# A change to a kernel

A Trainium2 kernel in raw Bass for eight cores. Each change is traced through the code before it is run; then its result is given, and at the end why.

## The inputs

From the reference program:

~~~python
kernel_name = 'mk_recurrent_d1_jaxref_2048_8c30a0'
def setup_inputs(seed: int = 0):
    np.random.seed(seed)
    _w = jnp.asarray
    def _L0_attn_setup():
        import jax, jax.numpy as jnp
        import numpy as np
        B, S, H, D = (2, 4096, 16, 128)
        HID = H * D
        C = 128
        EPS = 1e-06
        key = jax.random.key(seed)
        ks = jax.random.split(key, 9)
        sc = 0.02
        w = lambda k: jax.random.normal(k, (HID, HID), jnp.float32) * sc
        return {'x': jax.random.normal(ks[0], (B, S, HID), jnp.float32), 'Wq': w(ks[1]), 'bq': jnp.zeros((HID,), jnp.float32), 'Wk': w(ks[2]), 'bk': jnp.zeros((HID,), jnp.float32), 'Wv': w(ks[3]), 'bv': jnp.zeros((HID,), jnp.float32), 'Wo': w(ks[4]), 'bo': jnp.zeros((HID,), jnp.float32)}
    _L0_attn_in = _L0_attn_setup()
    def _L0_ffn_setup():
        import jax, jax.numpy as jnp
        import numpy as np
        EPS = 1e-05
        key = jax.random.key(seed)
        k1, k2 = jax.random.split(key)
        B, S, D_IN, D_OUT = (8, 2048, 2048, 2048)
        x = jax.random.normal(k1, (B, S, D_IN), dtype=jnp.float32)
        W = jax.random.normal(k2, (D_IN, D_OUT), dtype=jnp.float32)
        ln_w = jnp.ones((D_IN,), dtype=jnp.float32)
        ln_b = jnp.zeros((D_IN,), dtype=jnp.float32)
        return {'x': x, 'W': W, 'ln_w': ln_w, 'ln_b': ln_b}
    _L0_ffn_in = _L0_ffn_setup()
    _d = {
        "L0_attn_x": _L0_attn_in["x"],
        "L0_attn_Wq": _L0_attn_in["Wq"],
        "L0_attn_bq": _L0_attn_in["bq"],
        "L0_attn_Wk": _L0_attn_in["Wk"],
        "L0_attn_bk": _L0_attn_in["bk"],
        "L0_attn_Wv": _L0_attn_in["Wv"],
        "L0_attn_bv": _L0_attn_in["bv"],
        "L0_attn_Wo": _L0_attn_in["Wo"],
        "L0_attn_bo": _L0_attn_in["bo"],
        "L0_ffn_W": _L0_ffn_in["W"],
        "L0_ffn_ln_w": _L0_ffn_in["ln_w"],
        "L0_ffn_ln_b": _L0_ffn_in["ln_b"],
    }
    _x0 = _d["L0_attn_x"]
    _d["L0_attn_x"] = jax.random.normal(jax.random.fold_in(jax.random.key(seed), 1), (8, 4096, 2048), dtype=_x0.dtype)
    del _x0
    return _d
~~~

## The kernel

This version passes the check below. Parts that the changes do not touch are left out, as marked.

~~~python
import numpy as np
import ml_dtypes
from contextlib import ExitStack
import concourse.bass as bass
import concourse.mybir as mybir
from concourse.bass_utils import run_bass_kernel_spmd
F32 = mybir.dt.float32
BF16 = mybir.dt.bfloat16
AF = mybir.ActivationFunctionType
ALU = mybir.AluOpType
AX = mybir.AxisListType.X
S = 4096
D = 2048
H = 16
T = 1024
NP = S // T
NT = D // 128
MT = T // 128
EPS_LN = 1e-5
EPS_AT = 1e-6
N_CORES = 8
NG = 160
QK0 = 32
FO0 = 96
NCHUNK = 20
LAST_SLOT = 68
SCALE_SLOT = 20
def tern_slot(b):
    return 22 + (19 * b) // 4
TERN_AT = {tern_slot(b): b for b in range(16)}
B_AT = {tern_slot(4 * n + 3) + 3: n for n in range(4)}
def abs_step(a):
    return 17 + 2 * a if a < 7 else QK0 + 2 * (a - 7) + 1
ABS_AT = {abs_step(a): a for a in range(16)}
def ln_step(p, m):
    if p == 0:
        return FO0 + 16 * (2 + m // 4) + 1 + 4 * (m % 4)
    return FO0 + 16 * (m // 2) + 8 + 4 * (m % 2)
LN_AT = [{ln_step(p, m): (p + 1) * MT + m for m in range(MT)} if p + 1 < NP else {}
         for p in range(NP)]
def of_fo(i):
    n, m = divmod(i - FO0, 16)
    return n, m % 8, m >= 8
def turn_of_banks():
    turn = []
    for g in range(NP * NG):
        turn.append(("g", g))
        t = g - QK0
        if t == SCALE_SLOT:
            turn.append(("scale", 0))
        if t in B_AT:
            turn.append(("b", B_AT[t]))
    return turn
TURN = turn_of_banks()
PLACE = {what: k for k, what in enumerate(TURN)}
def unit(p, h, s):
    return (p * H + h) * 2 + s
def slot_units(t):
    hh, r = divmod(t, 4)
    def head(h, s):
        return (h, s) if 0 <= h < H else None
    if r == 0:
        return head(hh - 2, 1), head(hh - 1, 0), None
    if r == 1:
        return None, None, head(hh - 1, 0)
    if r == 2:
        return head(hh - 1, 0), head(hh - 1, 1), None
    return None, None, head(hh - 1, 1)
def build_nc():
    nc = bass.Bass("TRN2", target_bir_lowering=False, dynamic_dma_scratch_size=8192)
    x_in = nc.dram_tensor("x", [S, D], F32, kind="ExternalInput")
    y_out = nc.dram_tensor("y", [S, D], F32, kind="ExternalOutput")
    wv_in = nc.dram_tensor("w_v", [4, 128, 8192], F32, kind="ExternalInput")
    wqk_in = nc.dram_tensor("w_qk", [8, 128, 8192], F32, kind="ExternalInput")
    wo_in = nc.dram_tensor("w_o", [4, 128, 8192], F32, kind="ExternalInput")
    wf_in = nc.dram_tensor("w_f", [4, 128, 8192], F32, kind="ExternalInput")
    bq_in = nc.dram_tensor("b_q", [128, NT], F32, kind="ExternalInput")
    bk_in = nc.dram_tensor("b_k", [128, NT], F32, kind="ExternalInput")
    bv_in = nc.dram_tensor("b_v", [1, D], F32, kind="ExternalInput")
    bo_in = nc.dram_tensor("b_o", [1, D], F32, kind="ExternalInput")
    lnw_in = nc.dram_tensor("lnw", [128, NT], F32, kind="ExternalInput")
    lnb_in = nc.dram_tensor("lnb", [128, NT], F32, kind="ExternalInput")
    identb_in = nc.dram_tensor("identb", [128, 128], BF16, kind="ExternalInput")
    maskb_in = nc.dram_tensor("maskb", [128, 128], BF16, kind="ExternalInput")
    wscf = nc.dram_tensor("wscf", [4, 128, 8192], BF16, kind="Internal")
    with ExitStack() as ctx:
        e_ = ctx.enter_context
        def sb(name, shape, dt, cx=None):
            return (cx or ctx).enter_context(nc.sbuf_tensor(name, shape, dt))
# ... lines 90 to 101 left out
        lnw = sb("lnw_s", [128, NT], F32)
        lnb = sb("lnb_s", [128, NT], F32)
# ... lines 104 to 112 left out
        thr = sb("thr", [128, 2], F32)
# ... lines 114 to 116 left out
        with ExitStack() as cx:
# ... lines 118 to 123 left out
                am = [sb(f"am{i}", [128, 512], BF16, cy) for i in range(2)]
                cum = sb("cum", [128, 512], F32, cy)
                prod = sb("prod", [128, 512], BF16, cy)
                rz = sb("rz", [128, 512], F32, cy)
                ch = sb("ch", [128, 384], F32, cy)
                kvb = [sb(f"kvb{i}", [128, 512], BF16, cy) for i in range(2)]
            with ExitStack() as cy:
                xln = [sb(f"xln{i}", [128, D], F32, cy) for i in range(2)]
                xn = [sb(f"xn{i}", [128, D], BF16, cy) for i in range(2)]
                big = [sb(f"big{i}", [128, NT * T], BF16, cy) for i in range(2)]
                with ExitStack() as cz:
                    stg = [sb(f"stg{i}", [128, D], F32, cz) for i in range(2)]
                    tern = [sb(f"tern{i}", [128, D], BF16, cz) for i in range(4)]
                with ExitStack() as cz:
                    wpr = [sb(f"wpr{i}", [128, 2 * D], BF16, cz) for i in range(2)]
                big.append(sb("big2", [128, NT * T], BF16, cy))
                xfirst = xln + stg
        pj = [e_(nc.psum_tensor(f"pj{i}", [128, 512], F32)) for i in range(4)]
        px = [e_(nc.psum_tensor(f"px{i}", [128, 512], F32)) for i in range(2)]
        pa = e_(nc.psum_tensor("pa", [128, 512], F32))
        po = e_(nc.psum_tensor("po", [128, 512], F32))
        pxt = [t.ap().bitcast(BF16) for t in px]
        ptr = pxt + [t.ap().bitcast(BF16) for t in (pa, po)]
        def sem(name):
            return e_(nc.semaphore(name))
        s_id = sem("id")
        s_ini = sem("ini")
        s_w = [[sem(f"w{i}_{j}") for j in range(4)] for i in range(3)]
        s_x = [sem(f"x{i}") for i in range(4)]
        s_xt = [sem(f"xt{i}") for i in range(2)]
        s_xr = [sem(f"xr{i}") for i in range(4)]
        s_ys = [sem(f"ys{i}") for i in range(4)]
        s_br = [sem(f"br{i}") for i in range(2)]
        s_stg = [sem(f"stg{i}") for i in range(2)]
        s_wst = [sem(f"wst{i}") for i in range(2)]
        s_mm = sem("mm")
        s_scl = sem("scl")
        s_tr = sem("tr")
        s_bmm = sem("bmm")
        s_kt = sem("kt")
        s_a = sem("a")
# ... lines 165 to 170 left out
        s_abs = sem("abs")
        s_wp = sem("wp")
# ... lines 173 to 179 left out
        s_pseq = sem("pseq")
        s_acc = sem("acc")
        s_vseq = sem("vseq")
# ... lines 183 to 197 left out
        s_xn = sem("xn")
        s_ter = sem("ter")
        s_wsum = sem("wsum")
        s_thr = sem("thr")
        INI_ALL = 5 * 16
        def xbuf(p):
            return big[(2 * p) % 3]
        def vbuf(p):
            return big[(2 * p + 1) % 3]
        def blocks(ap):
            return ap.rearrange("p (j c) -> p j c", c=128)
        block = e_(nc.Block())
        @block.sync
        def _(sync):
            def load_first(m):
                if m >= 4:
                    sync.wait_ge(s_xn, m - 3)
                sync.dma_start(out=xfirst[m % 4][:, :],
                               in_=x_in[m * 128:(m + 1) * 128, :]
                               ).then_inc(s_x[m % 4], 16)
            def load_x(g):
                if g % MT == 0:
                    sync.wait_ge(s_nrm, g // MT * 32)
                sync.wait_ge(s_xn, g - 1)
                sync.dma_start(out=xln[g % 2][:, :],
                               in_=x_in[g * 128:(g + 1) * 128, :]
                               ).then_inc(s_x[g % 2], 16)
            def transpose_x(g):
                p, m = divmod(g, MT)
                if g == MT:
                    sync.wait_ge(s_wst[0], 8 * 16)
                    sync.wait_ge(s_wst[1], 8 * 16)
                    sync.wait_ge(s_acc, 16)
                if m == 0 and p > 1:
                    sync.wait_ge(s_mm, (p - 1) * NG)
                sync.wait_ge(s_xn, g + 1)
                sync.dma_start_transpose(
                    out=xbuf(p)[:, :].rearrange(
                        "p (i t) -> p i t", t=T)[:, :, m * 128:(m + 1) * 128],
                    in_=xn[g % 2][:, :]).then_inc(s_xt[g % 2], 16)
            def load_bias(p, e):
                k = p * 8 + e
                if 2 <= e < 6:
                    sync.wait_ge(s_vev, p * 32 + (e - 1) * 8)
                elif e >= 6:
                    sync.wait_ge(s_oev, p * 32 + (e - 5) * 8)
                elif p > 0:
                    sync.wait_ge(s_oev, (p - 1) * 32 + (e + 3) * 8)
                src = (bv_in, bo_in)[e // 4]
                n = e % 4
                sync.dma_start(
                    out=brow[k % 2][:, :],
                    in_=src[0:1, n * 512:(n + 1) * 512].broadcast_to([128, 512])
                    ).then_inc(s_br[k % 2], 16)
            def load_piece(a, second):
                n, q = divmod(a, 4)
                k = a + 16 * second
                if second:
                    if a < 2:
                        sync.wait_ge(s_abs, 15 + a)
                    else:
                        sync.wait_ge(s_wst[a % 2], 16 * (a // 2))
                        sync.wait_ge(s_acc, a - 1)
                elif a >= 2:
                    sync.wait_ge(s_abs, a - 1)
                else:
                    sync.wait_ge(s_xn, MT)
                sync.dma_start(out=stg[k % 2][:, :],
                               in_=wf_in[n, :, q * D:(q + 1) * D]
                               ).then_inc(s_stg[k % 2], 16)
            def store_piece(b):
                n, q = divmod(b, 4)
                sync.wait_ge(s_wp, b + 1)
                sync.dma_start(out=wscf[n, :, q * D:(q + 1) * D],
                               in_=wpr[b % 2][:, 0:D]).then_inc(s_wst[b % 2], 16)
            def load_xr(p, n, m):
                k = (p * 4 + n) * 8 + m
                if k >= 4:
                    sync.wait_ge(s_ys[k % 4], 16 * (k // 4))
                g = p * MT + m
                sync.dma_start(out=xy[k % 4][:, :],
                               in_=x_in[g * 128:(g + 1) * 128, n * 512:(n + 1) * 512]
                               ).then_inc(s_xr[k % 4], 16)
            def ternary(i):
                t = i - QK0
                if i in ABS_AT and ABS_AT[i] >= 2:
                    load_piece(ABS_AT[i], 0)
                if i == 15:
                    sync.wait_ge(s_mm, 14)
                    load_piece(0, 0)
                    load_piece(1, 0)
                if t == SCALE_SLOT - 1:
                    load_piece(0, 1)
                    load_piece(1, 1)
                if t - 1 in TERN_AT:
                    store_piece(TERN_AT[t - 1])
                if t - 4 in TERN_AT and TERN_AT[t - 4] + 2 < 16:
                    load_piece(TERN_AT[t - 4] + 2, 1)
            load_first(0)
            load_first(1)
            load_bias(0, 0)
            load_first(2)
            load_first(3)
            load_bias(0, 1)
# ... lines 302 to 326 left out
        def _(gpsimd):
            def load_chunk(c):
                p, ci = divmod(c, NCHUNK)
                sl = c % 3
                if c >= 3:
                    gpsimd.wait_ge(s_mm, 8 * (c - 2))
                if ci < 4:
                    src = wv_in[ci, :, :]
                elif ci < 12:
                    src = wqk_in[ci - 4, :, :]
                elif ci % 2 == 0:
                    n = (ci - 12) // 2
                    src = wscf[n, :, :]
                    if p == 0:
                        gpsimd.wait_ge(s_wst[0], 16 * (2 * n + 2))
                        gpsimd.wait_ge(s_wst[1], 16 * (2 * n + 2))
                else:
                    src = wo_in[(ci - 12) // 2, :, :]
                for j in range(4):
                    gpsimd.dma_start(out=ring[sl][:, j * D:(j + 1) * D],
                                     in_=src[:, j * D:(j + 1) * D]
                                     ).then_inc(s_w[sl][j], 16)
            def store_y(k):
                pn, m = divmod(k, 8)
                p, n = divmod(pn, 4)
                g = p * MT + m
                gpsimd.wait_ge(s_yd, k + 1)
                gpsimd.dma_start(
                    out=y_out[g * 128:(g + 1) * 128, n * 512:(n + 1) * 512],
                    in_=xy[k % 4][:, :]).then_inc(s_ys[k % 4], 16)
            chain = 0
            def chained(i):
                nonlocal chain
                chain += 1
                i.then_inc(s_pseq, 1)
                gpsimd.wait_ge(s_pseq, chain)
            def constants(b):
                n, q = divmod(b, 4)
                acc = c_b[:, n * 512:(n + 1) * 512]
                gpsimd.wait_ge(s_ter, b + 1)
                part = [stg[b % 2][:, 1024 + 512 * i:1536 + 512 * i] for i in range(2)]
                for i in range(4):
                    k = q * 4 + i
                    piece = tern[q][:, i * 512:(i + 1) * 512]
                    if k == 0:
                        chained(gpsimd.tensor_scalar(acc, piece, lnb[:, 0:1], None,
                                                     ALU.mult))
                        continue
                    chained(gpsimd.tensor_scalar(part[i % 2], piece, lnb[:, k:k + 1],
                                                 None, ALU.mult))
                    last = gpsimd.tensor_tensor(acc, acc, part[i % 2], ALU.add)
                    if i < 3:
                        chained(last)
                last.then_inc(s_acc, 1)
                gpsimd.wait_ge(s_acc, b + 1)
            load_chunk(0)
            gpsimd.wait_ge(s_xn, 3)
            load_chunk(1)
            gpsimd.wait_ge(s_mm, 6)
            load_chunk(2)
            gpsimd.wait_ge(s_ini, INI_ALL)
            for p in range(NP):
                for i in range(NG):
                    if p == 0 and i - 1 - QK0 in TERN_AT:
                        constants(TERN_AT[i - 1 - QK0])
                    c = p * NCHUNK + (i + 1) // 8 + 2
                    if i % 8 == 7 and c < NP * NCHUNK:
                        load_chunk(c)
                    k = p * NG + i - 1
                    if k > FO0 and (k % NG == NG - 1 or i - 1 >= FO0):
                        n, m, o = of_fo(k % NG)
# ... lines 398 to 400 left out
            for i in range(4):
                gpsimd.wait_ge(s_ys[i], 16 * (NP * 32 // 4))
        @block.scalar
        def _(scalar):
            chain = 0
            def chained(i):
                nonlocal chain
                chain += 1
                i.then_inc(s_aseq, 1)
                scalar.wait_ge(s_aseq, chain)
            def ln_rs(g):
# ... lines 412 to 422 left out
                scalar.activation(r2[:, r2c:r2c + 1], lst[i][:, 3:4], AF.Exp,
                                  scale=-0.5).then_inc(s_r, 1)
            def evict_qk(p, t):
                h, r = divmod(t, 4)
                j = p * 64 + t
                b = (bq, bk)[r // 2]
                scalar.wait_ge(s_mm, p * NG + QK0 + t + 1)
                bank = pj[PLACE["g", p * NG + QK0 + t] % 4]
                if j >= 2:
# ... lines 432 to 438 left out
            def recip_z(u):
                scalar.wait_ge(s_z, u + 1)
                if u > 0:
                    scalar.wait_ge(s_nrm, u)
                scalar.activation(rz[:, :], px[u % 2][:, :], AF.Ln,
                                  bias=eps_at[:, :]).then_inc(s_lnz, 1)
                scalar.wait_ge(s_lnz, u + 1)
                scalar.activation(rz[:, :], rz[:, :], AF.Exp, scale=-1.0
                                  ).then_inc(s_rz, 1)
            def state_first(u, h):
                if u % 2 == 1:
                    scalar.wait_ge(s_st, u)
                elif u >= 32:
                    scalar.wait_ge(s_st, u - 30)
                if u >= 2:
                    scalar.wait_ge(s_out, u - 1)
                scalar.copy(kvb[u % 2][:, 0:128], state[:, h * 128:(h + 1) * 128]
                            ).then_inc(s_s0, 1)
            def state_rest(u):
                scalar.wait_ge(s_ch, u + 1)
                scalar.copy(kvb[u % 2][:, 128:512], ch[:, :]).then_inc(s_s13, 1)
            def attention(p, t):
                z, a, kv = slot_units(t)
                if z:
                    recip_z(unit(p, *z))
                if a:
                    state_first(unit(p, *a), a[0])
                if kv:
                    state_rest(unit(p, *kv))
            def silu(p, n, m):
                j = (p * 4 + n) * 8 + m
                scalar.wait_ge(s_fev, j + 1)
                if j >= 8:
                    scalar.wait_ge(s_yd, j - 7)
                scalar.activation(sg[m][:, :], tf[j % 2][:, :], AF.Silu
                                  ).then_inc(s_silu, 1)
            def abs_piece(a):
                scalar.wait_ge(s_stg[a % 2], 16 * (a // 2 + 1))
                scalar.activation(stg[a % 2][:, :], stg[a % 2][:, :], AF.Abs,
                                  accum_out=wstat[:, a:a + 1]).then_inc(s_abs, 1)
            def weigh_piece(b):
                q = b % 4
                scalar.wait_ge(s_ter, b + 1)
                for i in range(4):
                    k = q * 4 + i
                    last = scalar.activation(
                        wpr[b % 2][:, i * 512:(i + 1) * 512],
                        tern[q][:, i * 512:(i + 1) * 512], AF.Copy,
                        scale=lnw[:, k:k + 1])
                last.then_inc(s_wp, 1)
            def ternary(i):
                t = i - QK0
                if i in ABS_AT:
                    abs_piece(ABS_AT[i])
                if t - 1 in TERN_AT:
                    weigh_piece(TERN_AT[t - 1])
                if t in B_AT:
                    n = B_AT[t]
                    scalar.wait_ge(s_bmm, n + 1)
                    scalar.copy(c_b[:, n * 512:(n + 1) * 512],
                                pj[PLACE["b", n] % 4][:, :]).then_inc(s_cb, 1)
            def copy_x(m):
                for half in range(2):
                    scalar.wait_ge(s_tr, 2 * m + half + 1)
                    last = scalar.copy(
                        xbuf(0)[:, :].rearrange("p (i t) -> p i t", t=T)[
                            :, half * 8:half * 8 + 8, m * 128:(m + 1) * 128],
                        blocks(ptr[(2 * m + half) % 4][:, :]))
                last.then_inc(s_xc, 1)
            scalar.dma_start(out=identb[:, :], in_=identb_in[:, :]).then_inc(s_id, 16)
            scalar.dma_start(out=maskb[:, :], in_=maskb_in[:, :]).then_inc(s_ini, 16)
            scalar.dma_start(out=bq[:, :], in_=bq_in[:, :]).then_inc(s_ini, 16)
            scalar.dma_start(out=bk[:, :], in_=bk_in[:, :]).then_inc(s_ini, 16)
            scalar.dma_start(out=lnw[:, :], in_=lnw_in[:, :]).then_inc(s_ini, 16)
            scalar.dma_start(out=lnb[:, :], in_=lnb_in[:, :]).then_inc(s_ini, 16)
            scalar.wait_ge(s_vini, 1)
            ln_rs(0)
            ln_rs(1)
            for m in range(MT):
                copy_x(m)
                if m + 2 < MT:
                    ln_rs(m + 2)
            scalar.wait_ge(s_ini, INI_ALL)
            for p in range(NP):
                for i in range(NG):
# ... lines 524 to 537 left out
        def _(vector):
            chain = 0
            def chained(i):
                nonlocal chain
                chain += 1
                i.then_inc(s_vseq, 1)
                vector.wait_ge(s_vseq, chain)
            def ln_stats(g):
                i = g % 2
                if g < MT:
                    xs = xfirst[g % 4]
                    vector.wait_ge(s_x[g % 4], 16 * (g // 4 + 1))
                else:
                    xs = xln[i]
                    vector.wait_ge(s_x[i], 16 * (2 + (g - MT) // 2 + 1))
                for j in range(4):
                    last = vector.bn_stats(bst[i][:, j * 6:(j + 1) * 6],
                                           xs[:, j * 512:(j + 1) * 512])
                chained(last)
                vector.bn_aggr(mv[i][:, :], bst[i][:, :]).then_inc(s_bn, 1)
            def ln_apply(g):
                i = g % 2
                xs = xfirst[g % 4] if g < MT else xln[i]
                vector.wait_ge(s_r, g + 1)
                if 2 <= g < MT + 2:
                    vector.wait_ge(s_tr, 2 * (g - 1))
                elif g >= MT + 2:
                    vector.wait_ge(s_xt[i], 16 * ((g - MT) // 2))
                vector.tensor_scalar(xn[i][:, :], xs[:, :], mv[i][:, 0:1],
                                     lst[i][:, 1:2], ALU.subtract, ALU.mult
                                     ).then_inc(s_xn, 1)
            def evict_v(p, n, m):
                k = p * 8 + n
                vector.wait_ge(s_mm, p * NG + n * 8 + m + 1)
                if m == 0:
                    vector.wait_ge(s_br[k % 2], 16 * (k // 2 + 1))
                c0 = m * D + n * 512
                vector.tensor_tensor(vbuf(p)[:, c0:c0 + 512],
                                     pj[PLACE["g", p * NG + n * 8 + m] % 4][:, :],
                                     brow[k % 2][:, :], ALU.add).then_inc(s_vev, 1)
            def finish_qk(p, t):
                h, r = divmod(t, 4)
# ... lines 580 to 588 left out
                vector.scalar_tensor_tensor(
                    dst[:, s * 512:(s + 1) * 512], ee[j % 2][:, :], 1.0,
                    er[j % 2][:, :], ALU.min, ALU.add).then_inc(s_kq, 1)
            def k_tokens(u):
                vector.wait_ge(s_kt, u + 1)
                if u >= 2:
                    vector.wait_ge(s_kv, u - 1)
                vector.tensor_copy(ktok[u % 2][:, :], pxt[u % 2][:, 0:512]
                                   ).then_inc(s_kft, 1)
            def mask(u):
                vector.wait_ge(s_a, u + 1)
                if u >= 2:
                    vector.wait_ge(s_out, u - 1)
                vector.tensor_tensor(
                    blocks(am[u % 2][:, :]), blocks(pa[:, :]),
                    maskb[:, :].unsqueeze(1).broadcast_to([128, 4, 128]),
                    ALU.mult).then_inc(s_am, 1)
            def sum_k(u, p, h, s):
                k = kh[h % 2][:, s * 512:(s + 1) * 512]
                vector.wait_ge(s_kq, p * 64 + h * 4 + 2 + s + 1)
                if u > 0:
                    vector.wait_ge(s_kc, u)
                vector.tensor_tensor_scan(cum[:, :], k, k, kc[:, h:h + 1],
                                          ALU.add, ALU.bypass).then_inc(s_scan, 1)
            def q_sum_k(u, h, s):
                vector.wait_ge(s_scan, u + 1)
                if u > 0:
                    vector.wait_ge(s_z, u)
                vector.tensor_tensor(prod[:, :], cum[:, :],
                                     qh[h % 2][:, s * 512:(s + 1) * 512], ALU.mult
                                     ).then_inc(s_prod, 1)
                vector.tensor_copy(kc[:, h:h + 1], cum[:, 511:512]).then_inc(s_kc, 1)
            def states(u, h):
# ... lines 622 to 630 left out
                vector.tensor_tensor(ch[:, 256:384], ch[:, 128:256], kv[:, 256:384],
                                     ALU.add).then_inc(s_ch, 1)
                vector.wait_ge(s_ch, u + 1)
                vector.wait_ge(s_s0, u + 1)
                vector.tensor_tensor(st, ch[:, 256:384], kv[:, 384:512], ALU.add
                                     ).then_inc(s_st, 1)
            def normalise(u, p, h, s):
                vector.wait_ge(s_out, u + 1)
                vector.wait_ge(s_rz, u + 1)
                vector.tensor_tensor(
                    bass.AP(vbuf(p), s * 4 * D + h * 128,
                            [[NT * T, 128], [D, 4], [1, 128]]),
                    blocks(po[:, :]), blocks(rz[:, :]), ALU.mult).then_inc(s_nrm, 1)
            def attention(p, t):
                z, a, kv = slot_units(t)
# ... lines 646 to 656 left out
            def threshold():
                vector.wait_ge(s_abs, 16)
                vector.reduce_sum(wsum[:, :], wstat[:, :], axis=AX).then_inc(s_wsum, 1)
            def threshold_out():
                tot = pj[PLACE["scale", 0] % 4]
                vector.wait_ge(s_scl, 1)
                vector.tensor_scalar(thr[:, 0:1], tot[:, 0:1], 0.5 / (D * D), None,
                                     ALU.mult)
                vector.tensor_scalar(thr[:, 1:2], tot[:, 0:1], -0.5 / (D * D), None,
                                     ALU.mult).then_inc(s_thr, 1)
            def ternary(b):
                n, q = divmod(b, 4)
                k = 16 + b
                vector.wait_ge(s_stg[k % 2], 16 * (k // 2 + 1))
                vector.wait_ge(s_thr, 1)
                if n > 0:
                    vector.wait_ge(s_acc, b - 3)
                    vector.wait_ge(s_wp, b - 3)
                chained(vector.tensor_scalar(tern[q][:, :], stg[k % 2][:, :],
                                             thr[:, 1:2], None, ALU.is_lt))
                vector.scalar_tensor_tensor(
                    tern[q][:, :], stg[k % 2][:, :], thr[:, 0:1], tern[q][:, :],
                    ALU.is_gt, ALU.subtract).then_inc(s_ter, 1)
            def evict_f(p, n, m):
                j = (p * 4 + n) * 8 + m
                i = FO0 + n * 16 + m
                vector.wait_ge(s_mm, p * NG + i + 1)
                if j >= 2:
                    vector.wait_ge(s_silu, j - 1)
                if p == 0 and m == 0:
                    vector.wait_ge(s_cb, n + 1)
                r2c = (p % 2) * MT + m
                vector.scalar_tensor_tensor(
                    tf[j % 2][:, :], pj[PLACE["g", p * NG + i] % 4][:, :], r2[:, r2c:r2c + 1],
                    c_b[:, n * 512:(n + 1) * 512], ALU.mult, ALU.add
                    ).then_inc(s_fev, 1)
            def evict_o(p, n, m):
                j = (p * 4 + n) * 8 + m
                i = FO0 + n * 16 + 8 + m
                k = p * 8 + 4 + n
                vector.wait_ge(s_mm, p * NG + i + 1)
                if m == 0:
                    vector.wait_ge(s_br[k % 2], 16 * (k // 2 + 1))
                if j >= 2:
                    vector.wait_ge(s_yd, j - 1)
                vector.tensor_tensor(to[j % 2][:, :],
                                     pj[PLACE["g", p * NG + i] % 4][:, :],
                                     brow[k % 2][:, :], ALU.add).then_inc(s_oev, 1)
                vector.wait_ge(s_oev, j + 1)
                vector.wait_ge(s_silu, j + 1)
# ... lines 707 to 709 left out
                vector.tensor_tensor(xy[j % 4][:, :], to[j % 2][:, :], xy[j % 4][:, :],
                                     ALU.add).then_inc(s_yd, 1)
            vector.memset(eps_ln[:, :], EPS_LN)
            vector.memset(eps_at[:, :], EPS_AT)
            vector.memset(ones_b[:, :], 1.0)
            vector.memset(ones_f[:, :], 1.0)
            vector.memset(kc[:, :], 0.0)
            vector.memset(state[:, :], 0.0).then_inc(s_vini, 1)
            ln_stats(0)
            ln_stats(1)
            ln_apply(0)
            vector.wait_ge(s_ini, INI_ALL)
            for p in range(NP):
                for i in range(NG):
                    t = i - QK0
                    if p == 0 and i + 2 < MT:
                        ln_stats(i + 2)
                    if p == 0 and i + 1 < MT:
                        ln_apply(i + 1)
                    if i < QK0:
                        evict_v(p, i // 8, i % 8)
                    if 0 <= t <= LAST_SLOT:
                        attention(p, t)
                    if QK0 <= i < FO0:
                        finish_qk(p, t)
# ... lines 735 to 752 left out
        def _(tensor):
            def take_bank(what):
                k = PLACE[what]
                if k >= 4:
                    kind, n = TURN[k - 4]
                    if kind == "scale":
                        tensor.wait_ge(s_thr, 1)
                    elif kind == "b":
                        tensor.wait_ge(s_cb, n + 1)
                    else:
                        p, i = divmod(n, NG)
                        if i < QK0:
                            tensor.wait_ge(s_vev, p * 32 + i + 1)
                        elif i < FO0:
                            tensor.wait_ge(s_evq, p * 64 + i - QK0 + 1)
                        elif (i - FO0) % 16 < 8:
                            tensor.wait_ge(
                                s_fev, p * 32 + (i - FO0) // 16 * 8 + i % 8 + 1)
                        else:
                            tensor.wait_ge(
                                s_oev, p * 32 + (i - FO0) // 16 * 8 + i % 8 + 1)
                return pj[k % 4]
            def wait_chunk(c, j):
                tensor.wait_ge(s_w[c % 3][j], 16 * (c // 3 + 1))
            def rows(p, i, c, src, m):
                bank = take_bank(("g", p * NG + i))
                for k in range(NT):
                    if i % 8 == 0 and k % 4 == 0:
                        wait_chunk(c, k // 4)
                    last = tensor.matmul(
                        bank[:, :], src(k, m), ring[c % 3][:, k * 512:(k + 1) * 512],
                        start=(k == 0), stop=(k == NT - 1))
                last.then_inc(s_mm, 1)
            def columns(p, h, r, c):
                bank = take_bank(("g", p * NG + QK0 + h * 4 + r))
# ... lines 788 to 799 left out
            def scores(u, p, h, s):
# ... lines 801 to 804 left out
                for j in range(4):
                    c0 = s * 512 + j * 128
                    last = tensor.transpose(pxt[u % 2][:, j * 128:(j + 1) * 128],
                                            k[:, c0:c0 + 128], identb[:, :])
                last.then_inc(s_kt, 1)
                if u > 0:
                    tensor.wait_ge(s_am, u)
                for j in range(4):
                    c0 = s * 512 + j * 128
                    last = tensor.matmul(pa[:, j * 128:(j + 1) * 128],
                                         k[:, c0:c0 + 128], q[:, c0:c0 + 128],
                                         start=True, stop=True)
                last.then_inc(s_a, 1)
            def outer(u, p, h, s):
                tensor.wait_ge(s_kft, u + 1)
                for j in range(4):
                    v0 = (s * 4 + j) * D + h * 128
                    last = tensor.matmul(px[u % 2][:, j * 128:(j + 1) * 128],
                                         ktok[u % 2][:, j * 128:(j + 1) * 128],
                                         vbuf(p)[:, v0:v0 + 128],
                                         start=True, stop=True)
                last.then_inc(s_kv, 1)
            def outputs(u, p, h, s):
                q = qh[h % 2]
# ... lines 829 to 837 left out
                for j in range(4):
# ... lines 839 to 843 left out
                    last = tensor.matmul(po[:, j * 128:(j + 1) * 128],
                                         vbuf(p)[:, v0:v0 + 128],
                                         am[u % 2][:, j * 128:(j + 1) * 128],
                                         start=False, stop=True)
                last.then_inc(s_out, 1)
            def attention(p, t):
                z, a, kv = slot_units(t)
                if z:
                    outputs(unit(p, *z), p, *z)
                if a:
                    scores(unit(p, *a), p, *a)
                if kv:
                    outer(unit(p, *kv), p, *kv)
            def ternary(t):
                if t == SCALE_SLOT:
                    bank = take_bank(("scale", 0))
                    tensor.wait_ge(s_wsum, 1)
                    tensor.matmul(bank[:, 0:1], ones_f[:, :], wsum[:, :],
                                  start=True, stop=True).then_inc(s_scl, 1)
                if t in B_AT:
                    n = B_AT[t]
                    bank = take_bank(("b", n))
                    tensor.wait_ge(s_acc, 4 * n + 4)
                    tensor.matmul(bank[:, :], ones_f[:, :],
                                  c_b[:, n * 512:(n + 1) * 512],
                                  start=True, stop=True).then_inc(s_bmm, 1)
            def transpose_x(m):
                tensor.wait_ge(s_xn, m + 1)
                if m >= 2:
                    tensor.wait_ge(s_xc, m - 1)
                for half in range(2):
                    bank = ptr[(2 * m + half) % 4]
                    for k in range(8):
                        c0 = (half * 8 + k) * 128
                        last = tensor.transpose(bank[:, k * 128:(k + 1) * 128],
                                                xn[m % 2][:, c0:c0 + 128],
                                                identb[:, :])
                    last.then_inc(s_tr, 1)
            tensor.wait_ge(s_vini, 1)
            tensor.wait_ge(s_id, 16)
            transpose_x(0)
            for p in range(NP):
                def xtile(k, m):
                    c0 = k * T + m * 128
                    return xbuf(p)[:, c0:c0 + 128]
                def otile(k, m):
                    c0 = m * D + k * 128
                    return vbuf(p)[:, c0:c0 + 128]
# ... lines 892 to 919 left out
_NC_CACHE = {}
def _get_nc():
    if "nc" not in _NC_CACHE:
        _NC_CACHE["nc"] = build_nc()
    return _NC_CACHE["nc"]
def kernel(L0_attn_x, L0_attn_Wq, L0_attn_bq, L0_attn_Wk, L0_attn_bk,
# ... lines 926 to 929 left out
    def colmajor16(v):
        return np.ascontiguousarray(
            np.asarray(v, dtype=np.float32).reshape(NT, 128).T)
    def tiles(w, width):
        w = np.asarray(w, dtype=np.float32).reshape(NT, 128, D // width, width)
        return np.ascontiguousarray(w.transpose(2, 1, 0, 3)).reshape(
            D // width, 128, NT * width)
    def row(v):
        return np.ascontiguousarray(np.asarray(v, dtype=np.float32).reshape(1, D))
    common = {
        "w_v": tiles(L0_attn_Wv, 512),
        "w_qk": np.ascontiguousarray(np.concatenate(
            [tiles(L0_attn_Wq, 256), tiles(L0_attn_Wk, 256)], axis=2)),
        "w_o": tiles(L0_attn_Wo, 512),
        "w_f": tiles(L0_ffn_W, 512),
# ... lines 945 to 962 left out
~~~

## The check

Each version is built for the chip and then run in the instruction-level simulator with its race detector on. The run must end, and the outputs must be finite and agree with the reference within bounds. A version can fail by a data race, a semaphore race, a deadlock, NaN or inf, wrong values, a read of memory that it has not written, or a refusal by the build. The simulator fills memory that was never written with NaN and refuses most reads of bytes that still belong to an earlier tile.

## Change 1, to the kernel above

~~~diff
--- before.py
+++ after.py
@@ -25,10 +25,10 @@
 NCHUNK = 20
 LAST_SLOT = 68
 SCALE_SLOT = 20
-def tern_slot(b):
-    return 22 + (19 * b) // 4
-TERN_AT = {tern_slot(b): b for b in range(16)}
-B_AT = {tern_slot(4 * n + 3) + 3: n for n in range(4)}
+def tern_slot(hb):
+    return 23 + 2 * hb
+TERN_AT = {tern_slot(hb): hb for hb in range(32)}
+B_AT = {tern_slot(8 * n + 7) + 5: n for n in range(4)}
 def abs_step(a):
     return 17 + 2 * a if a < 7 else QK0 + 2 * (a - 7) + 1
 ABS_AT = {abs_step(a): a for a in range(16)}
@@ -38,6 +38,8 @@
     return FO0 + 16 * (m // 2) + 8 + 4 * (m % 2)
 LN_AT = [{ln_step(p, m): (p + 1) * MT + m for m in range(MT)} if p + 1 < NP else {}
          for p in range(NP)]
+def stores_by(b, j):
+    return (b - j + 2) // 3
 def of_fo(i):
     n, m = divmod(i - FO0, 16)
     return n, m % 8, m >= 8
@@ -76,8 +78,8 @@
     wf_in = nc.dram_tensor("w_f", [4, 128, 8192], F32, kind="ExternalInput")
     bq_in = nc.dram_tensor("b_q", [128, NT], F32, kind="ExternalInput")
     bk_in = nc.dram_tensor("b_k", [128, NT], F32, kind="ExternalInput")
-    bv_in = nc.dram_tensor("b_v", [1, D], F32, kind="ExternalInput")
-    bo_in = nc.dram_tensor("b_o", [1, D], F32, kind="ExternalInput")
+    bv_in = nc.dram_tensor("b_v", [128, D], F32, kind="ExternalInput")
+    bo_in = nc.dram_tensor("b_o", [128, D], F32, kind="ExternalInput")
     lnw_in = nc.dram_tensor("lnw", [128, NT], F32, kind="ExternalInput")
     lnb_in = nc.dram_tensor("lnb", [128, NT], F32, kind="ExternalInput")
     identb_in = nc.dram_tensor("identb", [128, 128], BF16, kind="ExternalInput")
@@ -127,17 +129,18 @@
                 rz = sb("rz", [128, 512], F32, cy)
                 ch = sb("ch", [128, 384], F32, cy)
                 kvb = [sb(f"kvb{i}", [128, 512], BF16, cy) for i in range(2)]
+                part = sb("part", [128, 512], F32, cy)
             with ExitStack() as cy:
                 xln = [sb(f"xln{i}", [128, D], F32, cy) for i in range(2)]
                 xn = [sb(f"xn{i}", [128, D], BF16, cy) for i in range(2)]
                 big = [sb(f"big{i}", [128, NT * T], BF16, cy) for i in range(2)]
                 with ExitStack() as cz:
-                    stg = [sb(f"stg{i}", [128, D], F32, cz) for i in range(2)]
-                    tern = [sb(f"tern{i}", [128, D], BF16, cz) for i in range(4)]
+                    stg = [sb(f"stg{i}", [128, D], F32, cz) for i in range(3)]
+                    tern = [sb(f"tern{i}", [128, D], BF16, cz) for i in range(2)]
                 with ExitStack() as cz:
-                    wpr = [sb(f"wpr{i}", [128, 2 * D], BF16, cz) for i in range(2)]
+                    wpr = [sb(f"wpr{i}", [128, 2 * D], BF16, cz) for i in range(3)]
                 big.append(sb("big2", [128, NT * T], BF16, cy))
-                xfirst = xln + stg
+                xfirst = xln + stg[0:2]
         pj = [e_(nc.psum_tensor(f"pj{i}", [128, 512], F32)) for i in range(4)]
         px = [e_(nc.psum_tensor(f"px{i}", [128, 512], F32)) for i in range(2)]
         pa = e_(nc.psum_tensor("pa", [128, 512], F32))
@@ -154,8 +157,8 @@
         s_xr = [sem(f"xr{i}") for i in range(4)]
         s_ys = [sem(f"ys{i}") for i in range(4)]
         s_br = [sem(f"br{i}") for i in range(2)]
-        s_stg = [sem(f"stg{i}") for i in range(2)]
-        s_wst = [sem(f"wst{i}") for i in range(2)]
+        s_stg = [sem(f"stg{i}") for i in range(3)]
+        s_wst = [sem(f"wst{i}") for i in range(3)]
         s_mm = sem("mm")
         s_scl = sem("scl")
         s_tr = sem("tr")
@@ -225,9 +228,9 @@
             def transpose_x(g):
                 p, m = divmod(g, MT)
                 if g == MT:
-                    sync.wait_ge(s_wst[0], 8 * 16)
-                    sync.wait_ge(s_wst[1], 8 * 16)
-                    sync.wait_ge(s_acc, 16)
+                    for j in range(3):
+                        sync.wait_ge(s_wst[(j + 16) % 3], 16 * stores_by(16, j))
+                    sync.wait_ge(s_acc, 64)
                 if m == 0 and p > 1:
                     sync.wait_ge(s_mm, (p - 1) * NG)
                 sync.wait_ge(s_xn, g + 1)
@@ -247,29 +250,26 @@
                 n = e % 4
                 sync.dma_start(
                     out=brow[k % 2][:, :],
-                    in_=src[0:1, n * 512:(n + 1) * 512].broadcast_to([128, 512])
+                    in_=src[:, n * 512:(n + 1) * 512]
                     ).then_inc(s_br[k % 2], 16)
-            def load_piece(a, second):
-                n, q = divmod(a, 4)
-                k = a + 16 * second
-                if second:
-                    if a < 2:
-                        sync.wait_ge(s_abs, 15 + a)
-                    else:
-                        sync.wait_ge(s_wst[a % 2], 16 * (a // 2))
-                        sync.wait_ge(s_acc, a - 1)
-                elif a >= 2:
-                    sync.wait_ge(s_abs, a - 1)
+            def load_piece(k):
+                n, q = divmod(k % 16, 4)
+                if k < 3:
+                    sync.wait_ge(s_xn, MT)
+                elif k < 19:
+                    sync.wait_ge(s_abs, k - 2)
                 else:
-                    sync.wait_ge(s_xn, MT)
-                sync.dma_start(out=stg[k % 2][:, :],
+                    b = k - 19
+                    sync.wait_ge(s_wst[(b + 16) % 3], 16 * (b // 3 + 1))
+                sync.dma_start(out=stg[k % 3][:, :],
                                in_=wf_in[n, :, q * D:(q + 1) * D]
-                               ).then_inc(s_stg[k % 2], 16)
+                               ).then_inc(s_stg[k % 3], 16)
             def store_piece(b):
                 n, q = divmod(b, 4)
-                sync.wait_ge(s_wp, b + 1)
+                sync.wait_ge(s_wp, 2 * b + 2)
                 sync.dma_start(out=wscf[n, :, q * D:(q + 1) * D],
-                               in_=wpr[b % 2][:, 0:D]).then_inc(s_wst[b % 2], 16)
+                               in_=wpr[(b + 16) % 3][:, 0:D]
+                               ).then_inc(s_wst[(b + 16) % 3], 16)
             def load_xr(p, n, m):
                 k = (p * 4 + n) * 8 + m
                 if k >= 4:
@@ -280,19 +280,19 @@
                                ).then_inc(s_xr[k % 4], 16)
             def ternary(i):
                 t = i - QK0
-                if i in ABS_AT and ABS_AT[i] >= 2:
-                    load_piece(ABS_AT[i], 0)
-                if i == 15:
-                    sync.wait_ge(s_mm, 14)
-                    load_piece(0, 0)
-                    load_piece(1, 0)
-                if t == SCALE_SLOT - 1:
-                    load_piece(0, 1)
-                    load_piece(1, 1)
-                if t - 1 in TERN_AT:
-                    store_piece(TERN_AT[t - 1])
-                if t - 4 in TERN_AT and TERN_AT[t - 4] + 2 < 16:
-                    load_piece(TERN_AT[t - 4] + 2, 1)
+                if i == 14:
+                    sync.wait_ge(s_mm, 13)
+                    load_piece(0)
+                    load_piece(1)
+                    load_piece(2)
+                if i - 1 in ABS_AT:
+                    load_piece(ABS_AT[i - 1] + 3)
+                if t - 1 in TERN_AT and TERN_AT[t - 1] % 2 == 1:
+                    store_piece(TERN_AT[t - 1] // 2)
+                if t - 3 in TERN_AT and TERN_AT[t - 3] % 2 == 1:
+                    b = TERN_AT[t - 3] // 2
+                    if b < 13:
+                        load_piece(b + 19)
             load_first(0)
             load_first(1)
             load_bias(0, 0)
@@ -338,8 +338,9 @@
                     n = (ci - 12) // 2
                     src = wscf[n, :, :]
                     if p == 0:
-                        gpsimd.wait_ge(s_wst[0], 16 * (2 * n + 2))
-                        gpsimd.wait_ge(s_wst[1], 16 * (2 * n + 2))
+                        for j in range(3):
+                            gpsimd.wait_ge(s_wst[(j + 16) % 3],
+                                           16 * stores_by(4 * n + 4, j))
                 else:
                     src = wo_in[(ci - 12) // 2, :, :]
                 for j in range(4):
@@ -360,25 +361,22 @@
                 chain += 1
                 i.then_inc(s_pseq, 1)
                 gpsimd.wait_ge(s_pseq, chain)
-            def constants(b):
-                n, q = divmod(b, 4)
+            def constants(k):
+                n, i = divmod(k, 16)
+                b = k // 4
                 acc = c_b[:, n * 512:(n + 1) * 512]
-                gpsimd.wait_ge(s_ter, b + 1)
-                part = [stg[b % 2][:, 1024 + 512 * i:1536 + 512 * i] for i in range(2)]
-                for i in range(4):
-                    k = q * 4 + i
-                    piece = tern[q][:, i * 512:(i + 1) * 512]
-                    if k == 0:
-                        chained(gpsimd.tensor_scalar(acc, piece, lnb[:, 0:1], None,
-                                                     ALU.mult))
-                        continue
-                    chained(gpsimd.tensor_scalar(part[i % 2], piece, lnb[:, k:k + 1],
+                piece = tern[b % 2][:, (k % 4) * 512:(k % 4 + 1) * 512]
+                gpsimd.wait_ge(s_ter, k // 2 + 1)
+                if i == 0:
+                    gpsimd.tensor_scalar(acc, piece, lnb[:, 0:1], None, ALU.mult
+                                         ).then_inc(s_acc, 1)
+                else:
+                    gpsimd.wait_ge(s_acc, k)
+                    chained(gpsimd.tensor_scalar(part[:, :], piece, lnb[:, i:i + 1],
                                                  None, ALU.mult))
-                    last = gpsimd.tensor_tensor(acc, acc, part[i % 2], ALU.add)
-                    if i < 3:
-                        chained(last)
-                last.then_inc(s_acc, 1)
-                gpsimd.wait_ge(s_acc, b + 1)
+                    gpsimd.tensor_tensor(acc, acc, part[:, :], ALU.add
+                                         ).then_inc(s_acc, 1)
+            gpsimd.wait_ge(s_x[0], 16)
             load_chunk(0)
             gpsimd.wait_ge(s_xn, 3)
             load_chunk(1)
@@ -388,7 +386,9 @@
             for p in range(NP):
                 for i in range(NG):
                     if p == 0 and i - 1 - QK0 in TERN_AT:
-                        constants(TERN_AT[i - 1 - QK0])
+                        constants(2 * TERN_AT[i - 1 - QK0])
+                    if p == 0 and i - 2 - QK0 in TERN_AT:
+                        constants(2 * TERN_AT[i - 2 - QK0] + 1)
                     c = p * NCHUNK + (i + 1) // 8 + 2
                     if i % 8 == 7 and c < NP * NCHUNK:
                         load_chunk(c)
@@ -473,18 +473,18 @@
                 scalar.activation(sg[m][:, :], tf[j % 2][:, :], AF.Silu
                                   ).then_inc(s_silu, 1)
             def abs_piece(a):
-                scalar.wait_ge(s_stg[a % 2], 16 * (a // 2 + 1))
-                scalar.activation(stg[a % 2][:, :], stg[a % 2][:, :], AF.Abs,
+                scalar.wait_ge(s_stg[a % 3], 16 * (a // 3 + 1))
+                scalar.activation(stg[a % 3][:, :], stg[a % 3][:, :], AF.Abs,
                                   accum_out=wstat[:, a:a + 1]).then_inc(s_abs, 1)
-            def weigh_piece(b):
-                q = b % 4
-                scalar.wait_ge(s_ter, b + 1)
-                for i in range(4):
-                    k = q * 4 + i
+            def weigh_piece(hb):
+                b = hb // 2
+                scalar.wait_ge(s_ter, hb + 1)
+                for i in range(2):
+                    c0 = (hb % 2) * 1024 + i * 512
+                    k = (2 * hb + i) % 16
                     last = scalar.activation(
-                        wpr[b % 2][:, i * 512:(i + 1) * 512],
-                        tern[q][:, i * 512:(i + 1) * 512], AF.Copy,
-                        scale=lnw[:, k:k + 1])
+                        wpr[(b + 16) % 3][:, c0:c0 + 512],
+                        tern[b % 2][:, c0:c0 + 512], AF.Copy, scale=lnw[:, k:k + 1])
                 last.then_inc(s_wp, 1)
             def ternary(i):
                 t = i - QK0
@@ -559,6 +559,8 @@
                 i = g % 2
                 xs = xfirst[g % 4] if g < MT else xln[i]
                 vector.wait_ge(s_r, g + 1)
+                if g == MT:
+                    vector.wait_ge(s_acc, 64)
                 if 2 <= g < MT + 2:
                     vector.wait_ge(s_tr, 2 * (g - 1))
                 elif g >= MT + 2:
@@ -664,19 +666,20 @@
                                      ALU.mult)
                 vector.tensor_scalar(thr[:, 1:2], tot[:, 0:1], -0.5 / (D * D), None,
                                      ALU.mult).then_inc(s_thr, 1)
-            def ternary(b):
-                n, q = divmod(b, 4)
+            def ternary(hb):
+                b = hb // 2
                 k = 16 + b
-                vector.wait_ge(s_stg[k % 2], 16 * (k // 2 + 1))
+                c0 = (hb % 2) * 1024
+                t = tern[b % 2][:, c0:c0 + 1024]
+                w = stg[k % 3][:, c0:c0 + 1024]
+                vector.wait_ge(s_stg[k % 3], 16 * (k // 3 + 1))
                 vector.wait_ge(s_thr, 1)
-                if n > 0:
-                    vector.wait_ge(s_acc, b - 3)
-                    vector.wait_ge(s_wp, b - 3)
-                chained(vector.tensor_scalar(tern[q][:, :], stg[k % 2][:, :],
-                                             thr[:, 1:2], None, ALU.is_lt))
-                vector.scalar_tensor_tensor(
-                    tern[q][:, :], stg[k % 2][:, :], thr[:, 0:1], tern[q][:, :],
-                    ALU.is_gt, ALU.subtract).then_inc(s_ter, 1)
+                if b >= 2:
+                    vector.wait_ge(s_acc, 2 * hb - 6)
+                    vector.wait_ge(s_wp, hb - 3)
+                chained(vector.tensor_scalar(t, w, thr[:, 1:2], None, ALU.is_lt))
+                vector.scalar_tensor_tensor(t, w, thr[:, 0:1], t, ALU.is_gt,
+                                            ALU.subtract).then_inc(s_ter, 1)
             def evict_f(p, n, m):
                 j = (p * 4 + n) * 8 + m
                 i = FO0 + n * 16 + m
@@ -716,16 +719,19 @@
             vector.memset(kc[:, :], 0.0)
             vector.memset(state[:, :], 0.0).then_inc(s_vini, 1)
             ln_stats(0)
+            ln_apply(0)
             ln_stats(1)
-            ln_apply(0)
-            vector.wait_ge(s_ini, INI_ALL)
+            ln_apply(1)
+            ln_stats(2)
             for p in range(NP):
                 for i in range(NG):
                     t = i - QK0
+                    if p == 0 and i + 3 < MT:
+                        ln_stats(i + 3)
                     if p == 0 and i + 2 < MT:
-                        ln_stats(i + 2)
-                    if p == 0 and i + 1 < MT:
-                        ln_apply(i + 1)
+                        ln_apply(i + 2)
+                    if p == 0 and i == QK0:
+                        vector.wait_ge(s_ini, INI_ALL)
                     if i < QK0:
                         evict_v(p, i // 8, i % 8)
                     if 0 <= t <= LAST_SLOT:
@@ -863,7 +869,7 @@
                 if t in B_AT:
                     n = B_AT[t]
                     bank = take_bank(("b", n))
-                    tensor.wait_ge(s_acc, 4 * n + 4)
+                    tensor.wait_ge(s_acc, 16 * n + 16)
                     tensor.matmul(bank[:, :], ones_f[:, :],
                                   c_b[:, n * 512:(n + 1) * 512],
                                   start=True, stop=True).then_inc(s_bmm, 1)
@@ -935,7 +941,8 @@
         return np.ascontiguousarray(w.transpose(2, 1, 0, 3)).reshape(
             D // width, 128, NT * width)
     def row(v):
-        return np.ascontiguousarray(np.asarray(v, dtype=np.float32).reshape(1, D))
+        return np.ascontiguousarray(np.tile(
+            np.asarray(v, dtype=np.float32).reshape(1, D), (128, 1)))
     common = {
         "w_v": tiles(L0_attn_Wv, 512),
         "w_qk": np.ascontiguousarray(np.concatenate(
~~~

### Trace

1. Hunks, in order.
- `tern_slot(hb)` has 32 half-pieces at slots 23+2hb. `B_AT` is 5 after each eighth half.
- `stores_by(b, j)` counts stores per slot.
- `b_v`, `b_o` become [128, D]; `row` tiles them, and `load_bias` drops the broadcast.
- New `part`; `stg` 3, `tern` 2, `wpr` 3; `xfirst` uses `stg[0:2]`.
- `s_stg`, `s_wst` become three each.
- `transpose_x`, `load_piece`, `store_piece`, sync `ternary` and the chunk waits are re-indexed.
- `constants(k)` does one 512-column block; Pool gains `wait_ge(s_x[0], 16)`.
- `abs_piece` and `weigh_piece` follow the new slots. `ln_apply(MT)` waits `s_acc` 64. Vector `ternary` works on halves.
- The first layer-norm calls are reordered and the `s_ini` wait moves to i = 32. The B matmul waits 16n+16.

2. Space. `stg` 3×8192 plus `tern` 2×4096 is 32768 bytes, the old 2×8192 + 4×4096, and `big2` is 16×1024×2 = 32768 over the same bytes. `wpr` is 3×8192, so `wpr[j]` lies exactly on `stg[j]`. No growth there.

3. Where does `part` lie? It closes the attention group, which the second stack (`xln` 16 KiB, `xn` 8 KiB, then `big`) overlays. The printed members before it make 10.5 KiB; the rest are in the omitted lines after `with ExitStack() as cx:`, so the offset cannot be formed. Inside `xn`, the new `if g == MT: vector.wait_ge(s_acc, 64)` orders Pool's last use before xn[0] is rewritten, and g = 9 follows on Vector. Inside `xln`, `load_x(8)` would wait only on `s_nrm` 32 and `s_xn` 7. Inside `big[0]`, live projections would be hit. The placed wait fits `xn`; this stays an unseen point. Earlier `xn` readers finish first: part's first write waits on `s_ter`, behind `s_thr`, behind `s_scl` from a TensorE matmul later than all x transposes.

4. First-pass loads. Load k overwrites piece k-3. k = 0, 1, 2 wait `s_xn` 8, after Vector's last read of `stg[0:2]` as x. k = 3 waits `s_abs` 1; k = 10 waits 8; k = 18 waits 16. That is piece k-3 done each time. `abs_piece(15)` waits `s_stg[0]` at 16·6; slot 0 gets 0, 3, 6, 9, 12, 15, six loads. Each slot has one load in flight, as the Trainium skill's DMA page asks of a semaphore. Closed.

5. Second pass, overlaid bytes. b = 0 is k = 16, slot 1; `s_stg[1]` must reach 96, from 1, 4, 7, 10, 13, 16. Vector hb = 0 reads fp32 columns 0..1023, bytes 0..4095; Scalar then writes wpr[1] bytes 0..2047 after `s_ter` 1. Could that hit hb = 1's read? It reads bytes 4096..8191, and Scalar's second half writes only 2048..4095. Disjoint.

6. Store and reload. `store_piece(0)` waits `s_wp` 2, which follows `s_ter` 2, so both Vector reads are over. `load_piece(19)` waits `s_wst[1]` 16. Middle: b = 7, slot 23%3 = 2, count 7//3+1 = 3 (b = 1, 4, 7). Last: b = 12 loads k = 31, slot 1, count 5 (0, 3, 6, 9, 12). `stores_by(16, j)` gives 6, 5, 5, which is right; `stores_by(4, j)` gives 2, 1, 1. Each `wscf` chunk is read behind its four stores.

7. `tern` reuse. hb writes over hb-4. The readers are constants 2hb-8 and 2hb-7, so `s_acc` ≥ 2hb-6 and `s_wp` ≥ hb-3 are exact: hb = 4 wants 2 and 1; hb = 31 wants 56 and 28. The in-place pair is separated by `chained`.

8. Pool. k = 0 writes acc; k = 1 waits `s_acc` 1, writes `part`, is chained, adds. k = 2 waits 2, so part's reader and acc's writer are done. k = 16 starts a fresh `c_b` segment without an `s_acc` wait. Could its increment stand in for k = 15's at the B matmul's 16? An instruction completes when all eight cores are done, and each core takes its share of k = 15 before k = 16, so completions stay ordered; k = 17 waits for 17. Call order is 2hb at slot+1, 2hb+1 at slot+2, with slots two apart, so increasing. Operands are SBUF, fp32 pointer scalars, `lnb` behind `s_ini`. Legal.

9. Deadlock through B. n = 0: k = 15 runs at t = 39, i = 71, before that step's `load_chunk`; TensorE wants it at t = 42. n = 3: t = 87 against 90, i = 122. `evict_f` needs `s_cb` n+1 at t = 64+16n, against 42+16n. Chunk 12 loads at i = 79 (t = 47); store 3 is issued at t = 38. Chunk 18 loads at t = 95; store 15 at t = 86. Vector's hb needs constants six slots earlier, enough for Pool's `store_y` waits on the preceding group. k = 19 is loaded at t = 28, used at t = 35. `TURN` uses the new `B_AT` on every engine.

10. Start order. ln_apply(0) needs `s_r` 1 from ln_stats(0). Then stats(1), apply(1), stats(2). At i = 0: stats(3), apply(2), which needs `s_tr` 2 and ln_rs(2) behind copy_x(0); TensorE's first transpose precedes its loop. At i = 5: apply(7) needs `s_tr` 12, transposes through x(5); the fifth bank reuse waits only on an early `s_vev`. stats(4) needs load_first(4), behind `s_xn` 1. No cycle in printed lines; ln_rs is partly left out. mv[1] is rewritten by stats(3) after apply(1) returned past `s_r` 2, so its Scalar reader is finished.

11. Moved `s_ini`. Before i = 32 Vector reads `brow` under `s_br`, x and statistics; `maskb` comes with attention, after the wait. Pool's `s_x[0]` 16 is met by load_first(0); load 4 increments it only after `s_xn` 1. The bias slice is [128, 512] into [128, 512], with host rows tiled to 128.

12. Phase turn. `transpose_x(8)` writes `big2` over `stg`, `wpr`, `tern`; it waits all stores and `s_acc` 64, covering Scalar, Vector and Pool readers.

13. The counts agree at first, middle and last trips. The riskiest new access is Pool's write of `part` over bytes later used by layer norm, closed by `vector.wait_ge(s_acc, 64)` if it lies in `xn`; next is `wpr` over `stg`, closed by `s_ter`. The forecast is a pass, with doubt from the unseen offset.

Verdict before the run: it passes the check (chance of passing: 77 in 100).

### Result

The version passed the check.

## Why change 1 passed

A near version failed with a data race:

~~~text
RaceCondition: Single-core race (core 0)
READ(stg1) without proper synchronization with prior op WRITE(stg1) which is Pool instruction #46, but this READ is only synchronized with Pool instructions through #4.
Prior Instruction I-643 :  PL TensorScalarPtr out=[dt.float32@stg1_set+1536:[[2048, 128], [1, 512]]] in=[dt.bfloat16@tern0_set+512:[[2048, 128], [1, 512]], dt.float32@lnb_s_set+1:[[16, 128], [1, 1]]] op0=AluOpType.mult reverse0=False op1=AluOpType.bypass reverse1=False apply_transpose=False is_tensor_scalar_addr=False is_scalar_tensor_tensor=False is_tensor_tensor_scan=False negate_second_output=False  update:S[pseq]++1
[cut]
~~~

From that version to this one (the hunks that bear on the fault; 3 others are left out):

~~~diff
--- before.py
+++ after.py
@@ -130,4 +130,5 @@
                 ch = sb("ch", [128, 384], F32, cy)
                 kvb = [sb(f"kvb{i}", [128, 512], BF16, cy) for i in range(2)]
+                part = sb("part", [128, 512], F32, cy)
             with ExitStack() as cy:
                 xln = [sb(f"xln{i}", [128, D], F32, cy) for i in range(2)]
@@ -367,6 +367,4 @@
                 acc = c_b[:, n * 512:(n + 1) * 512]
                 piece = tern[b % 2][:, (k % 4) * 512:(k % 4 + 1) * 512]
-                half = 1024 + 512 * (k % 2)
-                part = stg[(b + 16) % 3][:, half:half + 512]
                 gpsimd.wait_ge(s_ter, k // 2 + 1)
                 if i == 0:
@@ -374,8 +372,9 @@
                                          ).then_inc(s_acc, 1)
                 else:
-                    chained(gpsimd.tensor_scalar(part, piece, lnb[:, i:i + 1], None,
-                                                 ALU.mult))
                     gpsimd.wait_ge(s_acc, k)
-                    gpsimd.tensor_tensor(acc, acc, part, ALU.add).then_inc(s_acc, 1)
+                    chained(gpsimd.tensor_scalar(part[:, :], piece, lnb[:, i:i + 1],
+                                                 None, ALU.mult))
+                    gpsimd.tensor_tensor(acc, acc, part[:, :], ALU.add
+                                         ).then_inc(s_acc, 1)
             gpsimd.wait_ge(s_x[0], 16)
             load_chunk(0)
~~~

The easiest place to break was Pool's scratch once `s_ter` counts half pieces. `constants(1)` starts after `gpsimd.wait_ge(s_ter, k // 2 + 1)`, which is `s_ter` 1: only hb = 0, columns 0..1023 of `stg1`, has been read. hb = 1 still has to read columns 1024..2047 and waits only on `s_stg` and `s_thr`, since `s_acc` is waited on only for `b >= 2`.

The near version took scratch there: `half = 1024 + 512 * (k % 2)`, which for k = 1 is 1536. The message's write at `stg1_set+1536`, with `tern0_set+512` and `lnb_s_set+1`, is that product. The READ's instruction is cut; it is likely Vector's half hb = 1. Weights could be replaced by products before they are classified.

Here `part = sb("part", [128, 512], F32, cy)` takes Pool's writes out of `stg`, `gpsimd.wait_ge(s_acc, k)` guards its reuse, and `vector.wait_ge(s_acc, 64)` orders it before layer norm rewrites `xn`, if it lies there. The kernel before the change also put scratch in `stg`, but its `s_ter` b + 1 came after Vector had read the whole piece.

The rule, from the code and the message: a semaphore releases only bytes whose readers precede its increment.

On a chip. No chip run of this version is shown, and a pass in the simulator leaves that open.

The trace in hindsight. The forecast was right. One phrase of step 3 is false, with no effect on the outcome: in the first pass `big[0]` is `xbuf(0)`, so it holds the transposed x that the projections read, not live projections. 

Step 5 decided most: it asked whether a half-piece signal lets another engine write bytes that hb = 1 still reads, and closed it for Scalar with bytes 2048..4095 against 4096..8191. The same question about Pool, which the near version fails, was never asked; moving scratch to `part` made it moot. Step 8 closed the reuse of `part`.

Step 3 left the offset of `part` open because its lines are left out; the pass shows no race reported there, not the offset. Step 10 leaned on the left-out body of `ln_rs` and on TensorE's left-out loop.

To carry over. When a completion signal is split from whole pieces to halves, recheck every scratch region carved from the piece's buffer: the first half's signal does not release bytes that the second half still has to read.
